# A change to a kernel

A Trainium2 kernel in Tile for eight cores. Each change is traced through the code before it is run; then its result is given, and at the end why.

## The reference

~~~python
import numpy as np
import jax
import jax.numpy as jnp
def _softmax(x, axis=-1):
    return jax.nn.softmax(x, axis=axis)
def _gelu(x):
    return jax.nn.gelu(x, approximate=True)
def _silu(x):
    return jax.nn.silu(x)
def _sigmoid(x):
    return jax.nn.sigmoid(x)
def _layernorm(x, axis=-1, eps=1e-5):
    m = jnp.mean(x, axis=axis, keepdims=True)
    v = jnp.var(x, axis=axis, keepdims=True)
    return (x - m) / jnp.sqrt(v + eps)
def _scatter_add(tgt, idx, src, axis=0):
    return tgt.at[idx].add(src)
def _segment_sum(src, seg, n):
    return jax.ops.segment_sum(src, seg, n)
kernel_name = 'mk_conv_seq_d1_conv_nchw1024_6e6e71'
def setup_float32(seed: int = 0):
    np.random.seed(seed)
    _w = jnp.asarray
    def _rec_inputs():
        import jax
        import jax.numpy as jnp
        _gk = jax.random.key(0)
        x = -0.000125 + 0.9999 * jax.random.normal(jax.random.fold_in(_gk, 1), (32, 1024, 32, 32), jnp.float32)
        return x
    x = _rec_inputs()
    def _L0_conv_setup():
        import jax, jax.numpy as jnp
        import numpy as np
        HPLANES = 256
        def _maxpool2(x):
            B, C, H, W = x.shape
            return x.reshape(B, C, H // 2, 2, W // 2, 2).max(axis=(3, 5))
        key = jax.random.key(0)
        ks = jax.random.split(key, 5)
        B, C, H, W = (32, 1024, 32, 32)
        hp = HPLANES
        std = 0.01
        return {'x': jax.random.normal(ks[0], (B, C, H, W), jnp.float32), 'theta_w': jax.random.normal(ks[1], (hp, C), jnp.float32) * std, 'theta_b': jnp.zeros((hp,), jnp.float32), 'phi_w': jax.random.normal(ks[2], (hp, C), jnp.float32) * std, 'phi_b': jnp.zeros((hp,), jnp.float32), 'g_w': jax.random.normal(ks[3], (hp, C), jnp.float32) * std, 'g_b': jnp.zeros((hp,), jnp.float32), 'z_w': jax.random.normal(ks[4], (C, hp), jnp.float32) * std, 'z_b': jnp.zeros((C,), jnp.float32)}
    _L0_conv_all = _L0_conv_setup()
    _L0_conv_in = {k: v for k, v in _L0_conv_all.items() if k in ('theta_w', 'theta_b', 'phi_w', 'phi_b', 'g_w', 'g_b', 'z_w', 'z_b', )}
    del _L0_conv_all
    return {
        "x": x,
        "L0_conv_theta_w": _L0_conv_in["theta_w"],
        "L0_conv_theta_b": _L0_conv_in["theta_b"],
        "L0_conv_phi_w": _L0_conv_in["phi_w"],
        "L0_conv_phi_b": _L0_conv_in["phi_b"],
        "L0_conv_g_w": _L0_conv_in["g_w"],
        "L0_conv_g_b": _L0_conv_in["g_b"],
        "L0_conv_z_w": _L0_conv_in["z_w"],
        "L0_conv_z_b": _L0_conv_in["z_b"],
    }
def reference_float32(x, L0_conv_theta_w, L0_conv_theta_b, L0_conv_phi_w, L0_conv_phi_b, L0_conv_g_w, L0_conv_g_b, L0_conv_z_w, L0_conv_z_b):
    import jax
    import jax.numpy as jnp
    def _L0_conv_ref(x, theta_w, theta_b, phi_w, phi_b, g_w, g_b, z_w, z_b):
        import jax, jax.numpy as jnp
        import numpy as np
        HPLANES = 256
        def _maxpool2(x):
            B, C, H, W = x.shape
            return x.reshape(B, C, H // 2, 2, W // 2, 2).max(axis=(3, 5))
        B, C, H, W = x.shape
        hp = theta_w.shape[0]
        q = jnp.einsum('bchw,dc->bdhw', x, theta_w) + theta_b[None, :, None, None]
        q = q.reshape(B, hp, H * W)
        xpool = _maxpool2(x)
        k = jnp.einsum('bchw,dc->bdhw', xpool, phi_w) + phi_b[None, :, None, None]
        k = k.reshape(B, hp, -1)
        v = jnp.einsum('bchw,dc->bdhw', xpool, g_w) + g_b[None, :, None, None]
        v = v.reshape(B, hp, -1)
        qk = jnp.einsum('bdn,bdm->bnm', q, k) * hp ** (-0.5)
        p = jax.nn.softmax(qk, axis=-1)
        vp = jnp.einsum('bdm,bnm->bdn', v, p)
        vp = vp.reshape(B, hp, H, W)
        out = jnp.einsum('bdhw,cd->bchw', vp, z_w) + z_b[None, :, None, None]
        return out + x
    def _gn(v, G=32, eps=1e-5):
        B_, C_, H_, W_ = v.shape
        g = v.reshape(B_, G, C_ // G, H_, W_)
        m = jnp.mean(g, axis=(2, 3, 4), keepdims=True)
        s = jnp.var(g, axis=(2, 3, 4), keepdims=True)
        return ((g - m) / jnp.sqrt(s + eps)).reshape(v.shape)
    def _ln_c(v, eps=1e-6):
        m = jnp.mean(v, axis=1, keepdims=True)
        s = jnp.var(v, axis=1, keepdims=True)
        return (v - m) / jnp.sqrt(s + eps)
    def _ln_t(v, eps=1e-5):
        m = jnp.mean(v, axis=-1, keepdims=True)
        s = jnp.var(v, axis=-1, keepdims=True)
        return (v - m) / jnp.sqrt(s + eps)
    def _to_tokens(v):
        B_, C_, H_, W_ = v.shape
        return v.reshape(B_, C_, H_ * W_).transpose(0, 2, 1)
    def _from_tokens(t, like):
        B_, C_, H_, W_ = like.shape
        return t.transpose(0, 2, 1).reshape(B_, C_, H_, W_)
    x = _L0_conv_ref(x, L0_conv_theta_w, L0_conv_theta_b, L0_conv_phi_w, L0_conv_phi_b, L0_conv_g_w, L0_conv_g_b, L0_conv_z_w, L0_conv_z_b)
    return x
_drawn_inputs = setup_float32
def setup_float32(seed=0):
    import zlib
    import numpy as np
    out = dict(_drawn_inputs(seed))
    spreads = {'L0_conv_theta_b': (0.0, 0.8),
     'L0_conv_phi_b': (0.0, 0.8),
     'L0_conv_g_b': (0.0, 0.467),
     'L0_conv_z_b': (0.0, 0.1)}
    factors = {'L0_conv_theta_w': 8.0, 'L0_conv_phi_w': 8.0}
    for name, (base, spread) in spreads.items():
        noise = np.random.default_rng([zlib.crc32(name.encode()), seed]).standard_normal(out[name].shape)
        drawn = base * np.exp(spread * noise) if base else spread * noise
        out[name] = jnp.asarray(drawn.astype(out[name].dtype))
    for name, factor in factors.items():
        out[name] = (out[name] * factor).astype(out[name].dtype)
    return out
def setup_inputs():
    return {k: jnp.asarray(v).astype(jnp.bfloat16) for k, v in setup_float32(0).items()}
def reference(**inputs):
    out = reference_float32(**{k: v.astype(jnp.float32) for k, v in inputs.items()})
    return jax.tree.map(lambda v: v.astype(jnp.bfloat16), out)
~~~

## The kernel

This version passes the check below.

~~~python
from concourse import mybir, bass
from concourse.libnrt import PhysicalAddress, logical_to_physical_core_id
from concourse.kernels.custom_comms.operand import get_peer_info
from concourse.masks import make_identity
ET = mybir.EngineType
AF = mybir.ActivationFunctionType
ALU = mybir.AluOpType
AX = mybir.AxisListType
BF = mybir.dt.bfloat16
F32 = mybir.dt.float32
NSLOT = 5
NL = 4
P = 128
NJ = 8
def input_shard_spec():
    return {}
def nslots(r):
    return 2 if r == 0 else (5 if r <= 2 else 4)
def batch_of(r, s):
    if s == 4:
        return 29 + r
    return (4 * r + 28) % 32 + s
def out_order():
    order = []
    for s in range(NSLOT):
        for j in range(NJ):
            for r in range(8):
                if s < nslots(r):
                    order.append((r, s, j))
    own = [(0, 0, j) for j in range(3)]
    return own + [o for o in order if o not in own]
def kernel(tc, ins, outs):
    nc = tc.nc
    out = outs[0]
    x = ins["x"]
    W = {k: ins["L0_conv_%s_w" % k] for k in ("theta", "phi", "g", "z")}
    B = {k: ins["L0_conv_%s_b" % k] for k in ("theta", "phi", "g", "z")}
    pid = nc.partition_id()
    with (
        tc.sbuf_pool(name="const", bufs=1) as cp,
        tc.sbuf_pool(name="xs", bufs=5) as xp_pool,
        tc.sbuf_pool(name="land", bufs=1) as lp,
        tc.sbuf_pool(name="work", bufs=2) as wk,
        tc.psum_pool(name="ps", bufs=2) as ps,
    ):
        land = {(r, l): lp.tile([P, 1024], BF, name="land_%d_%d" % (r, l)) for r in range(1, 8) for l in range(NL)}
        ident = cp.tile([P, P], BF, name="ident")
        make_identity(nc, ident[:])
        warm = cp.tile([P, 512], BF, name="warm")
        nc.vector.memset(warm[:], 0.0)
        stage = xp_pool.tile([P, 4, 2, 1024], BF, tag="xt", name="stage")
        for i, k in enumerate(("theta", "phi", "g")):
            nc.sync.dma_start(out=stage[:, i], in_=W[k].rearrange("(t p) c -> p t c", p=P))
        bias16 = cp.tile([P, 16], BF, name="bias16")
        nc.vector.memset(bias16[:, 6:8], 0.0)
        with nc.allow_non_contiguous_dma(reason="bias vectors, a value per partition"):
            for i, k in enumerate(("theta", "phi", "g")):
                nc.scalar.dma_start(out=bias16[:, 2 * i : 2 * i + 2], in_=B[k].rearrange("(t p) -> p t", p=P))
            nc.scalar.dma_start(out=bias16[:, 8:16], in_=B["z"].rearrange("(t p) -> p t", p=P))
        xt = []
        base = (pid * 4 + 28) % 32
        for s in range(NSLOT):
            t = xp_pool.tile([P, 8, 1024], BF, tag="xt", name="xt%d" % s)
            xt.append(t)
            if s >= 2:
                nc.vector.memset(t[:].rearrange("p c n -> p (c n)").bitcast(mybir.dt.uint32), 0)
            bidx = base + s if s < 4 else 29 + pid
            if s == 4:
                cond = (pid >= 1) & (pid <= 2)
                bidx = 30 + (pid == 2)
            elif s >= 2:
                cond = pid != 0
            else:
                cond = None
            src = x[bass.ds(bidx, 1)].rearrange("b (k p) h w -> p (b k) (h w)", p=P)
            step = 2
            for c in range(0, 8, step):
                kw = {} if cond is None else dict(cond=cond)
                nc.sync.dma_start(out=t[:, c : c + step, :], in_=src[:, c : c + step, :], **kw)
            if s == 0:
                nc.sync.dma_start(out=stage[:, 3].rearrange("p t (u d) -> p (t u) d", d=256), in_=W["z"].rearrange("(t p) d -> p t d", p=P))
        bias = cp.tile([P, 16], F32, name="bias")
        nc.vector.tensor_copy(bias[:], bias16[:])
        tb = cp.tile([P, 2], F32, name="tb")
        nc.vector.tensor_scalar(tb[:], bias[:, 0:2], 1.0 / 16.0, None, op0=ALU.mult)
        pb, gb, zb = bias[:, 2:4], bias[:, 4:6], bias[:, 8:16]
        for i in range(8):
            wp = ps.tile([P, 512], F32, tag="s", name="wp")
            nc.tensor.matmul(wp[:], warm[:, 0:128], warm[:], start=True, stop=True)
        wT = {}
        for i, k in enumerate(("theta", "phi", "g")):
            wT[k] = cp.tile([P, 8, 256], BF, name="wT_" + k)
            for h in range(2):
                tp = ps.tile([P, 4, 256], BF, tag="pt", name="tp")
                for c in range(4):
                    for t in range(2):
                        nc.tensor.transpose(tp[:, c, t * P : (t + 1) * P], stage[:, i, t, (4 * h + c) * P : (4 * h + c + 1) * P], ident[:])
                if h == 0:
                    nc.vector.tensor_copy(wT[k][:, 4 * h : 4 * h + 4], tp[:])
                else:
                    nc.scalar.copy(wT[k][:, 4 * h : 4 * h + 4], tp[:])
        zT = cp.tile([P, 2, 1024], BF, name="zT")
        def transpose_z():
            zn = stage[:, 3].rearrange("p t (u d) -> p (t u) d", d=256)
            for t in range(2):
                tp = ps.tile([P, 8, P], BF, tag="pt", name="tp")
                for u in range(8):
                    nc.tensor.transpose(tp[:, u], zn[:, u, t * P : (t + 1) * P], ident[:])
                if t == 0:
                    nc.vector.tensor_copy(zT[:, t].rearrange("p (u c) -> p u c", u=8), tp[:])
                else:
                    nc.scalar.copy(zT[:, t].rearrange("p (u c) -> p u c", u=8), tp[:])
        for s in range(NSLOT):
            t = xt[s]
            row = wk.tile([P, 8, 512], BF, tag="row", name="row", bufs=1)
            xq = wk.tile([P, 8, 256], BF, tag="xq", name="xq")
            q = wk.tile([P, 2, 1024], BF, tag="q", name="q")
            kk = wk.tile([P, 2, 256], BF, tag="kk", name="kk")
            vT = wk.tile([P, 2, 256], BF, tag="vT", name="vT")
            for c in range(0, 8, 2):
                xv = t[:, c : c + 2].rearrange("p c (h a w) -> p (c h) a w", a=2, w=32)
                rv = row[:, c : c + 2].rearrange("p c (h w) -> p (c h) w", w=32)
                nc.vector.tensor_tensor(rv, xv[:, :, 0], xv[:, :, 1], op=ALU.max)
                pv = row[:, c : c + 2].rearrange("p c (n a) -> p (c n) a", a=2)
                nc.vector.tensor_tensor(xq[:, c : c + 2].rearrange("p c n -> p (c n)"), pv[:, :, 0], pv[:, :, 1], op=ALU.max)
            kp = ps.tile([P, 2, 256], F32, tag="s", name="kp")
            vp_ = ps.tile([P, 2, 256], F32, tag="s", name="vps")
            def q_part(nh, chunks, qps):
                for c in chunks:
                    for d in range(2):
                        nc.tensor.matmul(qps[d][:], wT["theta"][:, c, d * P : (d + 1) * P], t[:, c, nh * 512 : (nh + 1) * 512], start=(c == 0), stop=(c == 7))
            def q_out(nh, qps):
                for d in range(2):
                    nc.scalar.activation(q[:, d, nh * 512 : (nh + 1) * 512], qps[d][:], AF.Identity, bias=tb[:, d : d + 1], scale=1.0 / 16.0)
            qps = [ps.tile([P, 512], F32, tag="mm", name="qps", bufs=4) for _ in range(2)]
            for c in range(8):
                q_part(0, [c], qps)
                for d in range(2):
                    nc.tensor.matmul(kp[:, d], wT["phi"][:, c, d * P : (d + 1) * P], xq[:, c], start=(c == 0), stop=(c == 7), skip_group_check=True)
                for m in range(2):
                    nc.tensor.matmul(vp_[:, m], xq[:, c, m * P : (m + 1) * P], wT["g"][:, c], start=(c == 0), stop=(c == 7), skip_group_check=True)
            for d in range(2):
                nc.scalar.activation(kk[:, d], kp[:, d], AF.Identity, bias=pb[:, d : d + 1], scale=1.0)
            q_out(0, qps)
            nc.vector.tensor_copy(vT[:], vp_[:])
            pT = wk.tile([P, 2, 1024], BF, tag="pT", name="pT")
            vv = wk.tile([P, 2, 1024], BF, tag="vv", name="vv")
            for nh in range(2):
                if nh == 1:
                    qps = [ps.tile([P, 512], F32, tag="mm", name="qps", bufs=4) for _ in range(2)]
                    q_part(1, range(8), qps)
                    q_out(1, qps)
                    if s == 0:
                        pass
                ptp = [ps.tile([P, 512], F32, tag="pt", name="ptp") for _ in range(2)]
                for pr in range(2):
                    sp = ps.tile([P, 2, 256], F32, tag="s", name="sp")
                    pe = wk.tile([P, 2, 256], BF, tag="pe", name="pe", bufs=3)
                    st = wk.tile([P, 8], F32, tag="st", name="st", bufs=4)
                    for i in range(2):
                        n0 = nh * 512 + (pr * 2 + i) * P
                        for d in range(2):
                            nc.tensor.matmul(sp[:, i], q[:, d, n0 : n0 + P], kk[:, d], start=(d == 0), stop=(d == 1), skip_group_check=True)
                    nc.vector.tensor_reduce(st[:, 0:2], sp[:], axis=AX.X, op=ALU.max, negate=True)
                    for i in range(2):
                        nc.scalar.activation(pe[:, i], sp[:, i], AF.Exp, bias=st[:, i : i + 1], scale=1.0, accum_out=st[:, 2 + i : 3 + i])
                    nc.vector.reciprocal(st[:, 4:6], st[:, 2:4])
                    for i in range(2):
                        dg = wk.tile([P, P], BF, tag="dg", name="dg", bufs=4)
                        nc.vector.tensor_scalar(dg[:], ident[:], st[:, 4 + i : 5 + i], None, op0=ALU.mult)
                        nn = (pr * 2 + i) * P
                        for m in range(2):
                            nc.tensor.matmul(ptp[m][:, nn : nn + P], pe[:, i, m * P : (m + 1) * P], dg[:], start=True, stop=True, skip_group_check=True)
                if s == 0 and nh == 0:
                    pass
                nc.vector.tensor_copy(pT[:, 0, nh * 512 : (nh + 1) * 512], ptp[0][:])
                nc.scalar.copy(pT[:, 1, nh * 512 : (nh + 1) * 512], ptp[1][:])
                for d in range(2):
                    vps = ps.tile([P, 512], F32, tag="mm", name="vps2", bufs=4)
                    for m in range(2):
                        nc.tensor.matmul(vps[:], vT[:, m, d * P : (d + 1) * P], pT[:, m, nh * 512 : (nh + 1) * 512], start=(m == 0), stop=(m == 1))
                    nc.scalar.activation(vv[:, d, nh * 512 : (nh + 1) * 512], vps[:], AF.Identity, bias=gb[:, d : d + 1], scale=1.0)
                if s == 0 and nh == 0:
                    transpose_z()
                if s == 0:
                    z_stage(nc, ps, zT, vv, t, zb, [(ct, nh) for ct in range(8)])
            if s != 0:
                z_stage(nc, ps, zT, vv, t, zb, [(ct, nh) for ct in range(8) for nh in range(2)])
        def chunk_parts(s, j):
            if s == 0:
                nh, c = j // 4, (j % 4) * 2
                return [xt[0][:, c + u, nh * 512 : (nh + 1) * 512] for u in range(2)]
            return [xt[s][:, j]]
        def out_view(b, s, j):
            o = out[b].rearrange("(k p) h w -> p k (h w)", p=P)
            if s == 0:
                nh, c = j // 4, (j % 4) * 2
                return o[:, c : c + 2, nh * 512 : (nh + 1) * 512]
            return o[:, j]
        def own_view(s, j):
            if s == 0:
                nh, c = j // 4, (j % 4) * 2
                return xt[0][:, c : c + 2, nh * 512 : (nh + 1) * 512]
            return xt[s][:, j]
        def peer(arm, rank):
            lg = arm.logical - arm.logical % 8 + rank
            return PhysicalAddress.from_phys(logical_to_physical_core_id(lg, arm.node_id_4), node_id=arm.node_id_4)
        lands = [land[r, l][:] for r in range(1, 8) for l in range(NL)]
        with tc.collective(replica_groups=[list(range(8))], shared_outs=lands, sems=8 * NL) as cc:
            recv = {(r, l): cc.sems[(r - 1) * NL + l] for r in range(1, 8) for l in range(NL)}
            credit = cc.sems[7 * NL :]
            for arm in tc.SwitchCoreId([ET.Pool, ET.SP], n=128):
                me = arm.logical % 8
                if me == 0:
                    cc.wait_entry_barrier(synchronizes=lands)
                    for r, s, j in out_order():
                        b = batch_of(r, s)
                        if r == 0:
                            nc.sync.dma_start(out=out_view(b, s, j), in_=own_view(s, j))
                            continue
                        g = s * NJ + j
                        l = g % NL
                        pa = peer(arm, r)
                        n = len(chunk_parts(s, j)) * bin(get_peer_info(pa, arm.pa).peer_dma_mask).count("1")
                        cc.wait_inc(recv[r, l], n, acquire=[land[r, l][:]])
                        lv = land[r, l][:]
                        if s == 0:
                            lv = lv.rearrange("p (u n) -> p u n", u=2)
                        nc.sync.dma_start(out=out_view(b, s, j), in_=lv)
                        if g + NL < nslots(r) * NJ:
                            pi = get_peer_info(arm.pa, pa)
                            one = pi.peer_dma_mask & -pi.peer_dma_mask
                            cc.remote_sem_update(credit[l], pid=pi.peer_pid, routing_id=pi.peer_routing_id, dma_engine_mask=one, release=[land[r, l][:]])
                else:
                    pi = get_peer_info(arm.pa, peer(arm, 0))
                    for g in range(nslots(me) * NJ):
                        s, j = g // NJ, g % NJ
                        l = g % NL
                        if g >= NL:
                            cc.wait_inc(credit[l], 1, block_collective=True)
                        parts = chunk_parts(s, j)
                        w = 1024 // len(parts)
                        for u, part in enumerate(parts):
                            cc.remote_dma(land[me, l][:, u * w : (u + 1) * w], part, remote_sem=recv[me, l], pid=pi.peer_pid, routing_id=pi.peer_routing_id, dma_engine_mask=pi.peer_dma_mask)
def z_stage(nc, ps, zT, vv, t, zb, pieces):
    for ct, nh in pieces:
        op = ps.tile([P, 512], F32, tag="mm", name="op", bufs=4)
        ns = slice(nh * 512, (nh + 1) * 512)
        for d in range(2):
            nc.tensor.matmul(op[:], zT[:, d, ct * P : (ct + 1) * P], vv[:, d, ns], start=(d == 0), stop=(d == 1))
        nc.vector.scalar_tensor_tensor(t[:, ct, ns], op[:], zb[:, ct : ct + 1], t[:, ct, ns], op0=ALU.add, op1=ALU.add)
~~~

## The check

Each version is built for the chip and then run in the instruction-level simulator with its race detector on. The run must end, and the outputs must be finite and agree with the reference within bounds. A version can fail by a data race, a semaphore race, a deadlock, NaN or inf, wrong values, a read of memory that it has not written, or a refusal by the build. The simulator fills memory that was never written with NaN and refuses most reads of bytes that still belong to an earlier tile. Tile gives a tile its slot at its first write; tiles of one tag take their slots in the order in which the code first writes them, while other ready work may be reordered; a deadlock over slots is found when the kernel is built.

## Change 1, to the kernel above

~~~diff
--- before.py
+++ after.py
@@ -12,6 +12,7 @@
 NL = 4
 P = 128
 NJ = 8
+OWN_FIRST = 3
 def input_shard_spec():
     return {}
 def nslots(r):
@@ -21,14 +22,18 @@
         return 29 + r
     return (4 * r + 28) % 32 + s
 def out_order():
-    order = []
-    for s in range(NSLOT):
-        for j in range(NJ):
-            for r in range(8):
-                if s < nslots(r):
-                    order.append((r, s, j))
-    own = [(0, 0, j) for j in range(3)]
-    return own + [o for o in order if o not in own]
+    first = [(0, 0, j) for j in range(OWN_FIRST)]
+    for j in range(NJ):
+        for r in range(8):
+            if (r, 0, j) not in first:
+                first.append((r, 0, j))
+    rest = []
+    for r in range(8):
+        n = (nslots(r) - 1) * NJ
+        for i in range(n):
+            pos = (i + 0.5) / n if r else 0.2 + 0.7 * (i + 0.5) / n
+            rest.append((pos, r, 1 + i // NJ, i % NJ))
+    return first + [(r, s, j) for _, r, s, j in sorted(rest)]
 def kernel(tc, ins, outs):
     nc = tc.nc
     out = outs[0]
@@ -38,199 +43,277 @@
     pid = nc.partition_id()
     with (
         tc.sbuf_pool(name="const", bufs=1) as cp,
-        tc.sbuf_pool(name="xs", bufs=5) as xp_pool,
+        tc.sbuf_pool(name="xs", bufs=1) as xp_pool,
         tc.sbuf_pool(name="land", bufs=1) as lp,
         tc.sbuf_pool(name="work", bufs=2) as wk,
         tc.psum_pool(name="ps", bufs=2) as ps,
     ):
         land = {(r, l): lp.tile([P, 1024], BF, name="land_%d_%d" % (r, l)) for r in range(1, 8) for l in range(NL)}
+        lands = [land[r, l][:] for r in range(1, 8) for l in range(NL)]
         ident = cp.tile([P, P], BF, name="ident")
         make_identity(nc, ident[:])
-        warm = cp.tile([P, 512], BF, name="warm")
-        nc.vector.memset(warm[:], 0.0)
-        stage = xp_pool.tile([P, 4, 2, 1024], BF, tag="xt", name="stage")
-        for i, k in enumerate(("theta", "phi", "g")):
-            nc.sync.dma_start(out=stage[:, i], in_=W[k].rearrange("(t p) c -> p t c", p=P))
-        bias16 = cp.tile([P, 16], BF, name="bias16")
-        nc.vector.memset(bias16[:, 6:8], 0.0)
-        with nc.allow_non_contiguous_dma(reason="bias vectors, a value per partition"):
-            for i, k in enumerate(("theta", "phi", "g")):
-                nc.scalar.dma_start(out=bias16[:, 2 * i : 2 * i + 2], in_=B[k].rearrange("(t p) -> p t", p=P))
-            nc.scalar.dma_start(out=bias16[:, 8:16], in_=B["z"].rearrange("(t p) -> p t", p=P))
-        xt = []
-        base = (pid * 4 + 28) % 32
-        for s in range(NSLOT):
-            t = xp_pool.tile([P, 8, 1024], BF, tag="xt", name="xt%d" % s)
-            xt.append(t)
-            if s >= 2:
-                nc.vector.memset(t[:].rearrange("p c n -> p (c n)").bitcast(mybir.dt.uint32), 0)
-            bidx = base + s if s < 4 else 29 + pid
-            if s == 4:
-                cond = (pid >= 1) & (pid <= 2)
-                bidx = 30 + (pid == 2)
-            elif s >= 2:
-                cond = pid != 0
+        xt = [xp_pool.tile([P, 8, 1024], BF, name="xt%d" % s) for s in range(NSLOT)]
+        for s in (2, 3):
+            nc.gpsimd.memset(xt[s][:].rearrange("p c n -> p (c n)").bitcast(mybir.dt.uint32), 0)
+        engines = {ET.PE, ET.Activation, ET.DVE, ET.SP}
+        with tc.manual_schedule(engines=engines):
+            compute(tc, nc, ins, W, B, x, pid, cp, wk, ps, xt, ident)
+        exchange(tc, nc, out, xt, land, lands)
+def compute(tc, nc, ins, W, B, x, pid, cp, wk, ps, xt, ident):
+    warm = cp.tile([P, 512], BF, name="warm")
+    nc.vector.memset(warm[:], 0.0)
+    stage = xt[4][:].rearrange("p c n -> p (c n)").rearrange("p (k t c) -> p k t c", k=4, t=2)
+    for i, k in enumerate(("theta", "phi", "g")):
+        nc.sync.dma_start(out=stage[:, i], in_=W[k].rearrange("(t p) c -> p t c", p=P))
+    brow = cp.tile([16, P], BF, name="brow")
+    nc.vector.memset(brow[:], 0.0)
+    for (i, n), k in zip(((0, 2), (2, 2), (4, 2), (8, 8)), ("theta", "phi", "g", "z")):
+        nc.scalar.dma_start(out=brow[i : i + n, :], in_=B[k].rearrange("(t p) -> t p", p=P))
+    base = (pid * 4 + 28) % 32
+    def load(s):
+        kw = {}
+        bidx = base + s
+        if s == 4:
+            kw = dict(cond=(pid >= 1) & (pid <= 2))
+            bidx = 30 + (pid == 2)
+        elif s >= 2:
+            kw = dict(cond=pid != 0)
+        src = x[bass.ds(bidx, 1)].rearrange("b (k p) h w -> p (b k) (h w)", p=P)
+        for c, n in ((0, 2), (2, 2), (4, 2), (6, 1), (7, 1)) if s == 0 else ((0, 2), (2, 2), (4, 2), (6, 2)):
+            nc.sync.dma_start(out=xt[s][:, c : c + n, :], in_=src[:, c : c + n, :], **kw)
+    load(0)
+    nc.sync.dma_start(out=stage[:, 3].rearrange("p t (u d) -> p (t u) d", d=256), in_=W["z"].rearrange("(t p) d -> p t d", p=P))
+    for s in range(1, 4):
+        load(s)
+    def bank(tag, shape, dt=F32, name="b"):
+        return ps.tile(shape, dt, tag=tag, name=name + "_" + tag, bufs={"mm": 3, "s": 2, "pt": 2, "kv": 1}[tag])
+    def warm_up(n):
+        for _ in range(n):
+            wp = bank("mm", [P, 512], name="wp")
+            nc.tensor.matmul(wp[:], warm[:, 0:P], warm[:], start=True, stop=True)
+    wT = {k: cp.tile([P, 8, 256], BF, name="wT_" + k) for k in ("theta", "phi", "g")}
+    zT = cp.tile([P, 2, 1024], BF, name="zT")
+    def transpose_w(i, k, on):
+        for h in range(2):
+            tp = bank("pt" if h else "s", [P, 4, 256], BF, name="tp")
+            for c in range(4):
+                for t in range(2):
+                    nc.tensor.transpose(tp[:, c, t * P : (t + 1) * P], stage[:, i, t, (4 * h + c) * P : (4 * h + c + 1) * P], ident[:])
+            if on[h] == "v":
+                nc.vector.tensor_copy(wT[k][:, 4 * h : 4 * h + 4], tp[:])
             else:
-                cond = None
-            src = x[bass.ds(bidx, 1)].rearrange("b (k p) h w -> p (b k) (h w)", p=P)
-            step = 2
-            for c in range(0, 8, step):
-                kw = {} if cond is None else dict(cond=cond)
-                nc.sync.dma_start(out=t[:, c : c + step, :], in_=src[:, c : c + step, :], **kw)
-            if s == 0:
-                nc.sync.dma_start(out=stage[:, 3].rearrange("p t (u d) -> p (t u) d", d=256), in_=W["z"].rearrange("(t p) d -> p t d", p=P))
-        bias = cp.tile([P, 16], F32, name="bias")
-        nc.vector.tensor_copy(bias[:], bias16[:])
-        tb = cp.tile([P, 2], F32, name="tb")
-        nc.vector.tensor_scalar(tb[:], bias[:, 0:2], 1.0 / 16.0, None, op0=ALU.mult)
-        pb, gb, zb = bias[:, 2:4], bias[:, 4:6], bias[:, 8:16]
-        for i in range(8):
-            wp = ps.tile([P, 512], F32, tag="s", name="wp")
-            nc.tensor.matmul(wp[:], warm[:, 0:128], warm[:], start=True, stop=True)
-        wT = {}
-        for i, k in enumerate(("theta", "phi", "g")):
-            wT[k] = cp.tile([P, 8, 256], BF, name="wT_" + k)
-            for h in range(2):
-                tp = ps.tile([P, 4, 256], BF, tag="pt", name="tp")
-                for c in range(4):
-                    for t in range(2):
-                        nc.tensor.transpose(tp[:, c, t * P : (t + 1) * P], stage[:, i, t, (4 * h + c) * P : (4 * h + c + 1) * P], ident[:])
-                if h == 0:
-                    nc.vector.tensor_copy(wT[k][:, 4 * h : 4 * h + 4], tp[:])
+                nc.scalar.copy(wT[k][:, 4 * h : 4 * h + 4], tp[:])
+    def transpose_z(t):
+        zn = stage[:, 3].rearrange("p t (u d) -> p (t u) d", d=256)
+        tp = bank("mm", [P, 8, P], BF, name="tp")
+        for u in range(8):
+            nc.tensor.transpose(tp[:, u], zn[:, u, t * P : (t + 1) * P], ident[:])
+        (nc.vector.tensor_copy if t == 0 else nc.scalar.copy)(zT[:, t].rearrange("p (u c) -> p u c", u=8), tp[:])
+    warm_up(9)
+    transpose_w(0, "theta", "va")
+    warm_up(2)
+    transpose_w(1, "phi", "va")
+    bias = cp.tile([P, 16], F32, name="bias")
+    tb = cp.tile([P, 2], F32, name="tb")
+    gb16 = cp.tile([P, 2], BF, name="gb16")
+    bp = bank("kv", [P, 16], BF, name="bp")
+    nc.tensor.transpose(bp[:], brow[:], ident[0:16, 0:16])
+    nc.vector.tensor_copy(bias[:], bp[:])
+    nc.vector.tensor_scalar(tb[:], bias[:, 0:2], 1.0 / 16.0, None, op0=ALU.mult)
+    nc.vector.tensor_copy(gb16[:], bias[:, 4:6])
+    warm_up(2)
+    transpose_w(2, "g", "aa")
+    warm_up(3)
+    pb, zbg = bias[:, 2:4], cp.tile([P, 8], F32, name="zbg")
+    def fold_gb():
+        zp = bank("kv", [P, 8], name="zp")
+        for ct in range(8):
+            for d in range(2):
+                nc.tensor.matmul(zp[:, ct : ct + 1], zT[:, d, ct * P : (ct + 1) * P], gb16[:, d : d + 1], start=(ct == 0 and d == 0), stop=(d == 1), skip_group_check=True)
+        nc.vector.tensor_tensor(zbg[:], zp[:], bias[:, 8:16], op=ALU.add)
+    class Slot:
+        def __init__(self, s):
+            self.s, self.t = s, xt[s]
+            self.row = wk.tile([P, 8, 512], BF, tag="row", name="row", bufs=1)
+            self.xq = wk.tile([P, 8, 256], BF, tag="xq", name="xq")
+            self.q = wk.tile([P, 2, 1024], BF, tag="q", name="q")
+            self.kk = wk.tile([P, 2, 256], BF, tag="kk", name="kk")
+            self.vT = wk.tile([P, 2, 256], BF, tag="vT", name="vT")
+            self.qps = {}
+        def pool(self, c, n):
+            xv = self.t[:, c : c + n].rearrange("p c (h a w) -> p (c h) a w", a=2, w=32)
+            rv = self.row[:, c : c + n].rearrange("p c (h w) -> p (c h) w", w=32)
+            nc.vector.tensor_tensor(rv, xv[:, :, 0], xv[:, :, 1], op=ALU.max)
+            pv = self.row[:, c : c + n].rearrange("p c (n a) -> p (c n) a", a=2)
+            nc.vector.tensor_tensor(self.xq[:, c : c + n].rearrange("p c n -> p (c n)"), pv[:, :, 0], pv[:, :, 1], op=ALU.max)
+        def q_mm(self, nh, d, cs):
+            if (nh, d) not in self.qps:
+                self.qps[nh, d] = bank("mm", [P, 512], name="q")
+            for c in cs:
+                nc.tensor.matmul(self.qps[nh, d][:], wT["theta"][:, c, d * P : (d + 1) * P], self.t[:, c, nh * 512 : (nh + 1) * 512], start=(c == 0), stop=(c == 7))
+        def q_out(self, nh, d, on="a"):
+            o, i = self.q[:, d, nh * 512 : (nh + 1) * 512], self.qps[nh, d][:]
+            if on == "a":
+                nc.scalar.activation(o, i, AF.Identity, bias=tb[:, d : d + 1], scale=1.0 / 16.0)
+            else:
+                nc.vector.tensor_scalar(o, i, 1.0 / 16.0, tb[:, d : d + 1], op0=ALU.mult, op1=ALU.add)
+        def q_step(self, nh, d):
+            self.q_mm(nh, d, range(8))
+            self.q_out(nh, d)
+        def k_mm(self, cs):
+            if cs[0] == 0:
+                self.kp = bank("kv", [P, 2, 256], name="k")
+            for c in cs:
+                for d in range(2):
+                    nc.tensor.matmul(self.kp[:, d], wT["phi"][:, c, d * P : (d + 1) * P], self.xq[:, c], start=(c == 0 and d == 0), stop=(c == 7), skip_group_check=True)
+        def k_out(self, on="aa"):
+            for d in range(2):
+                if on[d] == "a":
+                    nc.scalar.activation(self.kk[:, d], self.kp[:, d], AF.Identity, bias=pb[:, d : d + 1], scale=1.0)
                 else:
-                    nc.scalar.copy(wT[k][:, 4 * h : 4 * h + 4], tp[:])
-        zT = cp.tile([P, 2, 1024], BF, name="zT")
-        def transpose_z():
-            zn = stage[:, 3].rearrange("p t (u d) -> p (t u) d", d=256)
-            for t in range(2):
-                tp = ps.tile([P, 8, P], BF, tag="pt", name="tp")
-                for u in range(8):
-                    nc.tensor.transpose(tp[:, u], zn[:, u, t * P : (t + 1) * P], ident[:])
-                if t == 0:
-                    nc.vector.tensor_copy(zT[:, t].rearrange("p (u c) -> p u c", u=8), tp[:])
-                else:
-                    nc.scalar.copy(zT[:, t].rearrange("p (u c) -> p u c", u=8), tp[:])
-        for s in range(NSLOT):
-            t = xt[s]
-            row = wk.tile([P, 8, 512], BF, tag="row", name="row", bufs=1)
-            xq = wk.tile([P, 8, 256], BF, tag="xq", name="xq")
-            q = wk.tile([P, 2, 1024], BF, tag="q", name="q")
-            kk = wk.tile([P, 2, 256], BF, tag="kk", name="kk")
-            vT = wk.tile([P, 2, 256], BF, tag="vT", name="vT")
-            for c in range(0, 8, 2):
-                xv = t[:, c : c + 2].rearrange("p c (h a w) -> p (c h) a w", a=2, w=32)
-                rv = row[:, c : c + 2].rearrange("p c (h w) -> p (c h) w", w=32)
-                nc.vector.tensor_tensor(rv, xv[:, :, 0], xv[:, :, 1], op=ALU.max)
-                pv = row[:, c : c + 2].rearrange("p c (n a) -> p (c n) a", a=2)
-                nc.vector.tensor_tensor(xq[:, c : c + 2].rearrange("p c n -> p (c n)"), pv[:, :, 0], pv[:, :, 1], op=ALU.max)
-            kp = ps.tile([P, 2, 256], F32, tag="s", name="kp")
-            vp_ = ps.tile([P, 2, 256], F32, tag="s", name="vps")
-            def q_part(nh, chunks, qps):
-                for c in chunks:
-                    for d in range(2):
-                        nc.tensor.matmul(qps[d][:], wT["theta"][:, c, d * P : (d + 1) * P], t[:, c, nh * 512 : (nh + 1) * 512], start=(c == 0), stop=(c == 7))
-            def q_out(nh, qps):
+                    nc.vector.tensor_scalar(self.kk[:, d], self.kp[:, d], pb[:, d : d + 1], None, op0=ALU.add)
+        def k_step(self):
+            self.k_mm(range(8))
+            self.k_out()
+        def v_step(self):
+            vp = bank("kv", [P, 2, 256], name="v")
+            for c in range(8):
+                for m in range(2):
+                    nc.tensor.matmul(vp[:, m], self.xq[:, c, m * P : (m + 1) * P], wT["g"][:, c], start=(c == 0 and m == 0), stop=(c == 7), skip_group_check=True)
+            nc.scalar.copy(self.vT[:], vp[:])
+        def scores(self, u):
+            sp = bank("s", [P, 2, 256], name="sp")
+            pe = wk.tile([P, 2, 256], BF, tag="pe", name="pe", bufs=3)
+            st = wk.tile([P, 8], F32, tag="st", name="st", bufs=4)
+            for i in range(2):
+                n0 = (u * 2 + i) * P
                 for d in range(2):
-                    nc.scalar.activation(q[:, d, nh * 512 : (nh + 1) * 512], qps[d][:], AF.Identity, bias=tb[:, d : d + 1], scale=1.0 / 16.0)
-            qps = [ps.tile([P, 512], F32, tag="mm", name="qps", bufs=4) for _ in range(2)]
-            for c in range(8):
-                q_part(0, [c], qps)
-                for d in range(2):
-                    nc.tensor.matmul(kp[:, d], wT["phi"][:, c, d * P : (d + 1) * P], xq[:, c], start=(c == 0), stop=(c == 7), skip_group_check=True)
+                    nc.tensor.matmul(sp[:, i], self.q[:, d, n0 : n0 + P], self.kk[:, d], start=(d == 0), stop=(d == 1), skip_group_check=True)
+            nc.vector.tensor_reduce(st[:, 0:2], sp[:], axis=AX.X, op=ALU.max, negate=True)
+            for i in range(2):
+                nc.scalar.activation(pe[:, i], sp[:, i], AF.Exp, bias=st[:, i : i + 1], scale=1.0, accum_out=st[:, 2 + i : 3 + i])
+            return pe, st
+        def norm(self, st):
+            nc.vector.reciprocal(st[:, 4:6], st[:, 2:4])
+            dg = [wk.tile([P, P], BF, tag="dg", name="dg", bufs=4) for _ in range(2)]
+            for i in range(2):
+                nc.vector.tensor_scalar(dg[i][:], ident[:], st[:, 4 + i : 5 + i], None, op0=ALU.mult)
+            return dg
+        def p_T(self, u, pe, dg, pT, on):
+            tp = bank("pt", [P, 2, 256], name="tp")
+            for i in range(2):
                 for m in range(2):
-                    nc.tensor.matmul(vp_[:, m], xq[:, c, m * P : (m + 1) * P], wT["g"][:, c], start=(c == 0), stop=(c == 7), skip_group_check=True)
+                    nc.tensor.matmul(tp[:, m, i * P : (i + 1) * P], pe[:, i, m * P : (m + 1) * P], dg[i][:], start=True, stop=True, skip_group_check=True)
+            o = pT[:, :, (u % 2) * 256 : (u % 2) * 256 + 256]
+            (nc.vector.tensor_copy if on == "v" else nc.scalar.copy)(o, tp[:])
+        def vp(self, pT, on):
+            vv = wk.tile([P, 2, 512], BF, tag="vv", name="vv", bufs=2)
             for d in range(2):
-                nc.scalar.activation(kk[:, d], kp[:, d], AF.Identity, bias=pb[:, d : d + 1], scale=1.0)
-            q_out(0, qps)
-            nc.vector.tensor_copy(vT[:], vp_[:])
-            pT = wk.tile([P, 2, 1024], BF, tag="pT", name="pT")
-            vv = wk.tile([P, 2, 1024], BF, tag="vv", name="vv")
-            for nh in range(2):
-                if nh == 1:
-                    qps = [ps.tile([P, 512], F32, tag="mm", name="qps", bufs=4) for _ in range(2)]
-                    q_part(1, range(8), qps)
-                    q_out(1, qps)
-                    if s == 0:
-                        pass
-                ptp = [ps.tile([P, 512], F32, tag="pt", name="ptp") for _ in range(2)]
-                for pr in range(2):
-                    sp = ps.tile([P, 2, 256], F32, tag="s", name="sp")
-                    pe = wk.tile([P, 2, 256], BF, tag="pe", name="pe", bufs=3)
-                    st = wk.tile([P, 8], F32, tag="st", name="st", bufs=4)
-                    for i in range(2):
-                        n0 = nh * 512 + (pr * 2 + i) * P
-                        for d in range(2):
-                            nc.tensor.matmul(sp[:, i], q[:, d, n0 : n0 + P], kk[:, d], start=(d == 0), stop=(d == 1), skip_group_check=True)
-                    nc.vector.tensor_reduce(st[:, 0:2], sp[:], axis=AX.X, op=ALU.max, negate=True)
-                    for i in range(2):
-                        nc.scalar.activation(pe[:, i], sp[:, i], AF.Exp, bias=st[:, i : i + 1], scale=1.0, accum_out=st[:, 2 + i : 3 + i])
-                    nc.vector.reciprocal(st[:, 4:6], st[:, 2:4])
-                    for i in range(2):
-                        dg = wk.tile([P, P], BF, tag="dg", name="dg", bufs=4)
-                        nc.vector.tensor_scalar(dg[:], ident[:], st[:, 4 + i : 5 + i], None, op0=ALU.mult)
-                        nn = (pr * 2 + i) * P
-                        for m in range(2):
-                            nc.tensor.matmul(ptp[m][:, nn : nn + P], pe[:, i, m * P : (m + 1) * P], dg[:], start=True, stop=True, skip_group_check=True)
-                if s == 0 and nh == 0:
-                    pass
-                nc.vector.tensor_copy(pT[:, 0, nh * 512 : (nh + 1) * 512], ptp[0][:])
-                nc.scalar.copy(pT[:, 1, nh * 512 : (nh + 1) * 512], ptp[1][:])
-                for d in range(2):
-                    vps = ps.tile([P, 512], F32, tag="mm", name="vps2", bufs=4)
-                    for m in range(2):
-                        nc.tensor.matmul(vps[:], vT[:, m, d * P : (d + 1) * P], pT[:, m, nh * 512 : (nh + 1) * 512], start=(m == 0), stop=(m == 1))
-                    nc.scalar.activation(vv[:, d, nh * 512 : (nh + 1) * 512], vps[:], AF.Identity, bias=gb[:, d : d + 1], scale=1.0)
-                if s == 0 and nh == 0:
-                    transpose_z()
-                if s == 0:
-                    z_stage(nc, ps, zT, vv, t, zb, [(ct, nh) for ct in range(8)])
-            if s != 0:
-                z_stage(nc, ps, zT, vv, t, zb, [(ct, nh) for ct in range(8) for nh in range(2)])
-        def chunk_parts(s, j):
-            if s == 0:
-                nh, c = j // 4, (j % 4) * 2
-                return [xt[0][:, c + u, nh * 512 : (nh + 1) * 512] for u in range(2)]
-            return [xt[s][:, j]]
-        def out_view(b, s, j):
-            o = out[b].rearrange("(k p) h w -> p k (h w)", p=P)
-            if s == 0:
-                nh, c = j // 4, (j % 4) * 2
-                return o[:, c : c + 2, nh * 512 : (nh + 1) * 512]
-            return o[:, j]
-        def own_view(s, j):
-            if s == 0:
-                nh, c = j // 4, (j % 4) * 2
-                return xt[0][:, c : c + 2, nh * 512 : (nh + 1) * 512]
-            return xt[s][:, j]
-        def peer(arm, rank):
-            lg = arm.logical - arm.logical % 8 + rank
-            return PhysicalAddress.from_phys(logical_to_physical_core_id(lg, arm.node_id_4), node_id=arm.node_id_4)
-        lands = [land[r, l][:] for r in range(1, 8) for l in range(NL)]
-        with tc.collective(replica_groups=[list(range(8))], shared_outs=lands, sems=8 * NL) as cc:
-            recv = {(r, l): cc.sems[(r - 1) * NL + l] for r in range(1, 8) for l in range(NL)}
-            credit = cc.sems[7 * NL :]
-            for arm in tc.SwitchCoreId([ET.Pool, ET.SP], n=128):
-                me = arm.logical % 8
+                vps = bank("pt", [P, 512], name="vp")
+                for m in range(2):
+                    nc.tensor.matmul(vps[:], self.vT[:, m, d * P : (d + 1) * P], pT[:, m], start=(m == 0), stop=(m == 1))
+                (nc.vector.tensor_copy if on[d] == "v" else nc.scalar.copy)(vv[:, d], vps[:])
+            return vv
+        def z(self, nh, ct, vv, on):
+            op = bank("mm", [P, 512], name="op")
+            o = self.t[:, ct, nh * 512 : (nh + 1) * 512]
+            for d in range(2):
+                nc.tensor.matmul(op[:], zT[:, d, ct * P : (ct + 1) * P], vv[:, d], start=(d == 0), stop=(d == 1 and on == "v"))
+            if on == "v":
+                nc.vector.scalar_tensor_tensor(o, op[:], zbg[:, ct : ct + 1], o, op0=ALU.add, op1=ALU.add)
+            else:
+                nc.tensor.matmul(op[:], ident[:], o, start=False, stop=True)
+                nc.scalar.activation(o, op[:], AF.Identity, bias=zbg[:, ct : ct + 1], scale=1.0)
+        def back(self, nh, gap, zgap, zon):
+            pT = wk.tile([P, 2, 512], BF, tag="pT", name="pT", bufs=2)
+            a = [self.scores(2 * nh + i) for i in range(2)]
+            gap()
+            for i in range(2):
+                dg = self.norm(a[i][1])
+                self.p_T(i, a[i][0], dg, pT, "av"[i])
+            gap()
+            vv = self.vp(pT, "av")
+            gap()
+            for ct in range(8):
+                self.z(nh, ct, vv, zon[ct])
+                zgap()
+    def popper(steps):
+        def f():
+            if steps:
+                steps.pop(0)()
+        return f
+    cur = Slot(0)
+    for c, n in ((0, 2), (2, 2), (4, 2), (6, 1), (7, 1)):
+        cur.pool(c, n)
+        for d in range(2):
+            cur.q_mm(0, d, range(c, c + n))
+        cur.k_mm(range(c, c + n))
+    cur.q_out(0, 0, "a")
+    cur.q_out(0, 1, "v")
+    cur.k_out("av")
+    def zt():
+        transpose_z(0)
+        transpose_z(1)
+        fold_gb()
+    cur.back(0, popper([cur.v_step, zt]), lambda: None, "vavavava")
+    for d in range(2):
+        cur.q_step(1, d)
+    load(4)
+    for s in range(NSLOT):
+        nxt = Slot(s + 1) if s + 1 < NSLOT else None
+        qs, pools, kv = [], [], []
+        if nxt:
+            qs = [lambda nh=nh, d=d: nxt.q_step(nh, d) for nh in range(2) for d in range(2)]
+            pools = [lambda c=c: nxt.pool(c, 2) for c in range(0, 8, 2)]
+            kv = [nxt.k_step, nxt.v_step]
+        if s > 0:
+            cur.back(0, popper(qs), popper(pools), "vavavava")
+            rest = qs + kv
+            cur.back(1, popper(rest), lambda: None, "vvavvavv")
+        else:
+            rest = qs
+            cur.back(1, popper(rest), popper(pools), "vavavava")
+            rest += kv
+        for f in rest:
+            f()
+        cur = nxt
+def exchange(tc, nc, out, xt, land, lands):
+    def place(s, j):
+        if s == 0:
+            c = (j % 4) * 2
+            return slice(c, c + 2), slice((j // 4) * 512, (j // 4 + 1) * 512)
+        return slice(j, j + 1), slice(0, 1024)
+    def parts(s, j):
+        cs, ns = place(s, j)
+        return [xt[s][:, c, ns] for c in range(cs.start, cs.stop)]
+    def peer(arm, rank):
+        lg = arm.logical - arm.logical % 8 + rank
+        return PhysicalAddress.from_phys(logical_to_physical_core_id(lg, arm.node_id_4), node_id=arm.node_id_4)
+    with tc.collective(replica_groups=[list(range(8))], shared_outs=lands, sems=8 * NL) as cc:
+        recv = {(r, l): cc.sems[(r - 1) * NL + l] for r in range(1, 8) for l in range(NL)}
+        credit = cc.sems[7 * NL :]
+        for arm in tc.SwitchCoreId([ET.Pool, ET.SP], n=128):
+            me = arm.logical % 8
+            with tc.manual_schedule(engines={ET.SP, ET.Pool}):
                 if me == 0:
                     cc.wait_entry_barrier(synchronizes=lands)
                     for r, s, j in out_order():
-                        b = batch_of(r, s)
+                        cs, ns = place(s, j)
+                        ov = out[batch_of(r, s)].rearrange("(k p) h w -> p k (h w)", p=P)[:, cs, ns]
                         if r == 0:
-                            nc.sync.dma_start(out=out_view(b, s, j), in_=own_view(s, j))
+                            nc.sync.dma_start(out=ov, in_=xt[s][:, cs, ns])
                             continue
                         g = s * NJ + j
                         l = g % NL
+                        buf = land[r, l][:]
                         pa = peer(arm, r)
-                        n = len(chunk_parts(s, j)) * bin(get_peer_info(pa, arm.pa).peer_dma_mask).count("1")
-                        cc.wait_inc(recv[r, l], n, acquire=[land[r, l][:]])
-                        lv = land[r, l][:]
-                        if s == 0:
-                            lv = lv.rearrange("p (u n) -> p u n", u=2)
-                        nc.sync.dma_start(out=out_view(b, s, j), in_=lv)
+                        n = len(parts(s, j)) * bin(get_peer_info(pa, arm.pa).peer_dma_mask).count("1")
+                        cc.wait_inc(recv[r, l], n, acquire=[buf])
+                        nc.sync.dma_start(out=ov, in_=buf.rearrange("p (u n) -> p u n", u=len(parts(s, j))))
                         if g + NL < nslots(r) * NJ:
                             pi = get_peer_info(arm.pa, pa)
                             one = pi.peer_dma_mask & -pi.peer_dma_mask
-                            cc.remote_sem_update(credit[l], pid=pi.peer_pid, routing_id=pi.peer_routing_id, dma_engine_mask=one, release=[land[r, l][:]])
+                            cc.remote_sem_update(credit[l], pid=pi.peer_pid, routing_id=pi.peer_routing_id, dma_engine_mask=one, release=[buf])
                 else:
                     pi = get_peer_info(arm.pa, peer(arm, 0))
                     for g in range(nslots(me) * NJ):
@@ -238,14 +321,7 @@
                         l = g % NL
                         if g >= NL:
                             cc.wait_inc(credit[l], 1, block_collective=True)
-                        parts = chunk_parts(s, j)
-                        w = 1024 // len(parts)
-                        for u, part in enumerate(parts):
+                        ps_ = parts(s, j)
+                        w = 1024 // len(ps_)
+                        for u, part in enumerate(ps_):
                             cc.remote_dma(land[me, l][:, u * w : (u + 1) * w], part, remote_sem=recv[me, l], pid=pi.peer_pid, routing_id=pi.peer_routing_id, dma_engine_mask=pi.peer_dma_mask)
-def z_stage(nc, ps, zT, vv, t, zb, pieces):
-    for ct, nh in pieces:
-        op = ps.tile([P, 512], F32, tag="mm", name="op", bufs=4)
-        ns = slice(nh * 512, (nh + 1) * 512)
-        for d in range(2):
-            nc.tensor.matmul(op[:], zT[:, d, ct * P : (ct + 1) * P], vv[:, d, ns], start=(d == 0), stop=(d == 1))
-        nc.vector.scalar_tensor_tensor(t[:, ct, ns], op[:], zb[:, ct : ct + 1], t[:, ct, ns], op0=ALU.add, op1=ALU.add)
~~~

### Trace

1. Hunks in order.
- `OWN_FIRST` and `out_order` rebuild the order in which core 0 drains chunks.
- The `xs` pool goes to `bufs=1` with five named tiles. `stage` becomes a view of `xt[4]`. Zeroing of `xt[2]` and `xt[3]` moves to GpSimd, and the zeroing of `xt[4]` goes.
- `compute` runs in `tc.manual_schedule`. Biases come through `brow`, a transpose and `bp`.
- PSUM tags become mm 3, s 2, pt 2, kv 1. Accumulation flags for k and v change, `gb` folds into `zbg`, and some z pieces add x through `ident`.
- Slot work is interleaved through `popper`.
- `exchange` merges the view helpers and puts each arm under `manual_schedule`.

2. Does `out_order` keep every chunk once, and in order per sender? `first` holds (0,0,0..2), then every (r,0,j) not already there: 64 entries. `rest` for r=0 has n=8, all s=1. For r=1,2, n=32 gives s=1..4; for others n=24 gives s=1..3. For one r, `pos` rises with i, so `sorted` keeps g = 8, 9, ... ascending. Rank 1 gets g=0..39, matching `nslots(me) * NJ` = 40. Each chunk occurs once, ascending per sender.

3. Can the credits stall or be miscounted? Rank 3 sends g=0..3 into l=0..3, and at g=4 waits on `credit[0]`. Core 0 drains g=0, starts the output DMA, and updates `credit[0]` with `release=[buf]`. At g=28, 28+4=32 is not below 32, so no surplus credit is given; the sender waited for g=4..31, 28 credits, and g=0..27 grants 28. A second increment on `recv[r,l]` needs a credit that follows its earlier wait. The update waits on the preceding output DMA, never on a later chunk, so program order makes no cycle. Senders' compute does not depend on core 0.

4. Shapes in the exchange. For s=0, j=5: c=2, ns=512:1024, two parts of 512, and `buf` is viewed as [128,2,512] against `ov` [128,2,512]. For s=2, j=7: one part of 1024, u=1, [128,1,1024] on both sides. `n` uses `len(parts)`: 2 or 1 times the mask count, matching the sends.

5. Is `xt[4]` written before it is read on cores that skip `load(4)`? `stage` has 4·2·1024 = 8192 elements per partition, exactly [8,1024]. Theta, phi, g go to k=0..2 and z to k=3, so all bytes hold finite weights. Cores other than 1 and 2 compute finite rubbish there; `nslots` never sends it. `load(4)` comes after `transpose_z` in program order, and its overwrite waits for the stage reads, an access-history dependency. Tiles 2 and 3 are zeroed by GpSimd before the conditional loads, so core 0 reads zeros.

6. Biases. `brow` [16,128] is zeroed, then rows 0:2, 2:4, 4:6 and 8:16 filled; rows 6 and 7 stay zero. The transpose with `ident[0:16, 0:16]` writes `bp` [128,16] bf16, the input's dtype, 16 columns starting on a word. Column 8+ct holds z_b of channel tile ct, as `bias[:, 8:16]` uses it.

7. Banks: 3+2+2+1 = 8 of 2 KiB. [P,4,256] bf16 is 2048 bytes, [P,2,256] F32 is 2048, [P,8,P] bf16 is 2048. Exactly full.

8. Is `start=(c == 0 and d == 0)` right with both halves of k in one bank? The Trainium skill's PSUM page says a first matmul clears the written bits of the whole bank in the quadrants it writes, and one without the flag overwrites where the bit is clear. So c=0,d=0 clears all 512 columns, c=0,d=1 overwrites columns 256:511, and c=1 onward adds to both. The v group does likewise, after k in the same bank: m=0 clears k's bits. `zp`: ct=0,d=0 clears; ct=1,d=0 overwrites; d=1 adds. Correct.
The old form, with `start=(c == 0)` for both d, would by that rule drop the c=0 term of d=0. That it stayed within bounds is a mild doubt: were the simulator to clear only the written elements, the new flags would add v's m=1 onto k's leftovers. The stated rule, and the simulator following the written bits, favour the new flags.

9. Other groups. `scores` finishes i=0 before starting i=1. `p_T` uses start and stop each time, leaving earlier data intact. `z` with "a" runs start, middle, then `ident` on `o` with stop, in one bank; the activation then overwrites `o` after the matmul read it.

10. Algebra. Softmax rows sum to one, so z·(vp+gb)+zb = z·vp+(z·gb+zb), which is `zbg`. `tensor_scalar` on q computes in·1/16+tb, equal to the ScalarE form. `zbg` is written in `zt`, the second gap of the first `back`, before the first `z`.

11. Does program order ever demand a slot whose release comes later? mm: slot 0 holds two q tiles through the c loop with no third request until after `q_out`. Each `q_step`, `z` and `transpose_z` evacuates at once. kv: `bp`, then kp from c=0 to `k_out`, then v, then `zp`; later k then v, each evacuated. s: two `sp`, each read by max and Exp in `scores`. pt: each copied at once. pe 3 for two live, dg 4 for two per `norm`, st 4 for two live. `row` with one buffer: `Slot(1)` pools only after `Slot(0)` finished. No cycle.

12. Gap counts. Slot 0, nh=0: pops `v_step`, then `zt`, then nothing; `vp` comes after `v_step`, so vT exists. s=0 second `back`: three q steps and four pools; the remainder is q(1,1), k, v, run by the last loop. s=2: first `back` pops three q and four pools, the second q(1,1), k, v. Thus k always follows all four pools. s=4: empty lists and `nxt` None. The lambdas run before `nxt` is rebound.

13. In-place writes. Slot 0, nh=0 overwrites columns 0:512 while q(1,d) reads 512:1024; pooling has ended. Later slots have both q halves and the pooling done beforehand.

14. Two engines read one bank in `k_out("av")`: ScalarE half 0, VectorE half 1. The Trainium skill's PSUM page makes same-bank access by two engines a collision, even for reads; Tile serialises same-bank pairs within one tensor, and `kp` is one tensor. The printed lines do not show `manual_schedule` itself; it names engines for ordering, and nothing printed turns dependency tracking off.

15. Operand rules. GpSimd memsets touch SBUF only. `tensor_tensor` into `zbg` has one PSUM input. The N=1 moving operand `gb16[:, d : d + 1]` is bf16 like `zT`. Space falls: the sixth `xt` rotation use, `pT` and `vv` shrink, and the additions are tens of bytes to 256.

16. Weighing: no certain fault appears. The riskiest new access is v's m=1 first write into the bank k just filled, closed by `start=(c == 0 and m == 0)` clearing the whole bank. Residual risk lies in the unseen `manual_schedule` inside the switch arms and in the simulator's clearing rule. The forecast is that the version should pass.

Verdict before the run: it passes the check (chance of passing: 77 in 100).

### Result

The version passed the check.

## Why change 1 passed

A near version gave wrong values:

~~~text
AssertionError: relative error 3.502952e+02 > 2e-2
assert 350.29521504077564 < 0.02
~~~

From that version to this one:

~~~diff
--- before.py
+++ after.py
@@ -71,5 +71,5 @@
         nc.scalar.dma_start(out=brow[i : i + n, :], in_=B[k].rearrange("(t p) -> t p", p=P))
     base = (pid * 4 + 28) % 32
-    for s in range(NSLOT):
+    def load(s):
         kw = {}
         bidx = base + s
@@ -82,6 +82,8 @@
         for c, n in ((0, 2), (2, 2), (4, 2), (6, 1), (7, 1)) if s == 0 else ((0, 2), (2, 2), (4, 2), (6, 2)):
             nc.sync.dma_start(out=xt[s][:, c : c + n, :], in_=src[:, c : c + n, :], **kw)
-        if s == 0:
-            nc.sync.dma_start(out=stage[:, 3].rearrange("p t (u d) -> p (t u) d", d=256), in_=W["z"].rearrange("(t p) d -> p t d", p=P))
+    load(0)
+    nc.sync.dma_start(out=stage[:, 3].rearrange("p t (u d) -> p (t u) d", d=256), in_=W["z"].rearrange("(t p) d -> p t d", p=P))
+    for s in range(1, 4):
+        load(s)
     def bank(tag, shape, dt=F32, name="b"):
         return ps.tile(shape, dt, tag=tag, name=name + "_" + tag, bufs={"mm": 3, "s": 2, "pt": 2, "kv": 1}[tag])
@@ -257,4 +259,5 @@
     for d in range(2):
         cur.q_step(1, d)
+    load(4)
     for s in range(NSLOT):
         nxt = Slot(s + 1) if s + 1 < NSLOT else None
~~~

The place most likely to break is the aliasing of the weights with slot 4: `stage = xt[4][:]...` puts theta, phi, g and z in the bytes that `load(4)` later fills with x. Tile derives dependencies from program order, so a read sees the last write traced before it. That rule follows from the language's tracking of RAW and WAR hazards and fits the result.

In the near version the loop `for s in range(NSLOT)` traced slot 4's load before any `transpose_w` or `transpose_z`. Its `cond` holds for pid 1 and 2, so there the transposes read x, of spread about 1, as weights. Everything was ordered and finite, so the run reported wrong values, relative error 350.295 against 0.02. The message names no core; ranks 1 and 2 are likely the wrong ones.

Here `for s in range(1, 4)` stops short. `load(4)` is traced after `cur.back(0, popper([cur.v_step, zt]), ...)`, whose second gap ran both `transpose_z` calls, so the load must wait for all reads of `stage`. Slot 4's first reader, `nxt.q_step` in the pass s=3, comes later still. In the kernel before the change `stage` was its own tile of tag `xt` with `bufs=5`, so `xt4` received a slot only after `stage` was released.

On a chip. No chip run of this version is shown, and a pass in the simulator leaves that open.

The trace in hindsight. The forecast was right. Step 5 decided it: it placed `load(4)` after `transpose_z` and held the overwrite to the stage reads; step 16 nevertheless named a PSUM access as the riskiest.

Step 11 is false in "`Slot(1)` pools only after `Slot(0)` finished": the pools are popped inside slot 0's `cur.back(1, ...)`; only slot 0's pooling is finished. Step 15 is false in "Space falls: the sixth `xt` rotation use": five slots before, five tiles now, so `xs` is unchanged; `pT` and `vv` alone save 8 KiB.

The pass settles, for the simulator, the doubts about the accumulation flags in step 8 and about `manual_schedule`. Step 14 and the residual risk in step 16 rested on that unseen code.

To carry over. When one tile is reused as staging for other data, check that the load which overwrites it stands in the code after the last read of the staged data and before the first read of the new data; ordered accesses in the wrong program order give finite wrong values.
